# A change to a kernel

A Trainium2 kernel in raw Bass for eight cores. Each change is traced through the code before it is run; then its result is given, and at the end why.

## The inputs

From the reference program:

~~~python
kernel_name = 'mk_conv_seq_d2_conv_nchw64_r2_8c1685'
~~~

The reference program's inputs, by name, type and shape, before any split over the cores:

~~~text
x: float32 [32, 32, 32, 32]
L0_conv_pe_g: float32 [32]
L0_conv_pe_b: float32 [32]
L0_conv_norm1_g: float32 [2, 32]
L0_conv_norm1_b: float32 [2, 32]
L0_conv_qkv_w: float32 [2, 32, 96]
L0_conv_qkv_b: float32 [2, 96]
L0_conv_proj_w: float32 [2, 32, 32]
L0_conv_proj_b: float32 [2, 32]
L0_conv_rpb: float32 [2, 225, 8]
L0_conv_norm2_g: float32 [2, 32]
L0_conv_norm2_b: float32 [2, 32]
L0_conv_fc1_w: float32 [2, 32, 64]
L0_conv_fc1_b: float32 [2, 64]
L0_conv_fc2_w: float32 [2, 64, 32]
L0_conv_fc2_b: float32 [2, 32]
L1_conv_Wg: float32 [16, 32]
L1_conv_bg: float32 [16]
L1_conv_Wz: float32 [32, 16]
L1_conv_bz: float32 [32]
~~~

## The kernel

This version passes the check below. Parts that the changes do not touch are left out, as marked.

~~~python
import itertools
from contextlib import ExitStack
import numpy as np
import concourse.bass as bass
from concourse import mybir
F32 = mybir.dt.float32
F32R = mybir.dt.float32r
ACT = mybir.ActivationFunctionType
ALU = mybir.AluOpType
AX_X = mybir.AxisListType.X
P = 128
CORES = 8
C, SIDE = 32, 32
QUAD = P // C
IMGS = QUAD
TOK = SIDE * SIDE
WS, SHIFT, NH = 8, 4, 8
HD = C // NH
WTOK = WS * WS
SCALE = HD ** -0.5
HID = 2 * C
CI = C // 2
EPS = 1e-5
HALF = 512
HALVES = TOK // HALF
UNITS0 = (SIDE // WS) * (SIDE // (2 * WS))
GCOL = 32
def shape_constants():
# ... lines 29 to 42 left out
    cols["onehot"] = np.tile(np.eye(WTOK, dtype=f), (2, 2))
# ... lines 44 to 63 left out
    for t, differ in enumerate((dx, dy, dx | dy)):
        mask[:, t] = np.tile(np.where(differ, f(-100), f(0)), (2, 1))
# ... lines 66 to 70 left out
    cols["den"] = np.tile(p[:, None] % 32 == CI, (1, C)).astype(f)
    return beside(cols)
def beside(cols):
    at, spans = 0, {}
    for name, a in cols.items():
        spans[name] = (at, at + a.shape[1])
        at += a.shape[1]
    return np.concatenate(list(cols.values()), 1), spans
def window_pairs():
    y, x = np.divmod(np.arange(WTOK), WS)
    return (y[:, None] - y[None] + WS - 1) * (2 * WS - 1) + x[:, None] - x[None] + WS - 1
def lay_out(w):
    f = np.float32
    def images(a):
        return np.tile(a.reshape(C, -1), (QUAD, 1))
    cols = {"pe_g": images(w["pe_g"]), "pe_b": images(w["pe_b"])}
    for b in range(2):
        for name, key, at in (("n1g", "norm1_g", 0), ("n1b", "norm1_b", 0), ("n2g", "norm2_g", 0), ("n2b", "norm2_b", 0),
                              ("qb", "qkv_b", 0), ("kb", "qkv_b", C), ("vb", "qkv_b", 2 * C), ("pb", "proj_b", 0),
                              ("f2b", "fc2_b", 0), ("f1b0_", "fc1_b", 0), ("f1b1_", "fc1_b", C)):
# ... lines 91 to 110 left out
def build(nc, x, consts, spans, weights, places, biases, out):
    ctx = ExitStack()
    with ctx:
        def sb(name, shape, dt=F32, where=ctx):
            return where.enter_context(nc.sbuf_tensor(name, shape, dt))
        def sem(name):
            return ctx.enter_context(nc.semaphore(name))
        ps = ctx.enter_context(nc.psum_tensor("ps", [P, 8, HALF], F32))
# ... lines 119 to 121 left out
        def const(name):
            return cst[:, spans[name][0]:spans[name][1]]
# ... lines 124 to 127 left out
        def v(name):
            return wts[:, places[name][0]:places[name][1]]
# ... lines 130 to 142 left out
        def fold(blk, c):
            return folds[:, blk, c:c + 1]
# ... lines 145 to 152 left out
        hi4 = sb("hi4", [P, TOK], F32R)
        lo4 = sb("lo4", [P, TOK], F32R)
        lop = sb("lop", [P, QUAD, TOK], F32R)
        rop = sb("rop", [P, QUAD, TOK], F32R)
        m16 = sb("m16", [P, 2, 8, 2])
        m8 = sb("m8", [P, 2, 4])
        cr = sb("cr", [4, 2, P], F32R)
        ys = sb("ys", [P, 2, HALF])
        nd2 = sb("nd2", [P, 2, 2 * P])
        rcp = sb("rcp", [P, 2, P])
        tmp = sb("tmp", [P, 2, P])
        res = sb("res", [P, 2, P // SIDE, SIDE])
        sq = sb("sq", [P, HALVES, HALF])
        sd = sb("sd", [P, HALVES, P])
        rs = sb("rs", [P, HALVES, P])
        warm = sb("warm", [P, 16])
        ge = sb("ge", [P, 2, 2, HALF])
        qm = sb("qm", [P, 2, 4, 2, WTOK], F32R)
        kbx = sb("kbx", [P, 2, 4, NH, WTOK], F32R)
        kd = sb("kd", [P, 2, 4, 2, WTOK])
        qx = sb("qx", [P, 2, 4, NH, WTOK])
        ind = sb("ind", [64, 4, P], F32R)
        vx = sb("vx", [P, 2, 4, NH, 32])
        hn = sb("hn", [P, TOK])
        hs = sb("hs", [P, 2, P])
        q32 = sb("q32", [P, 2, 2, WTOK])
        k32 = sb("k32", [P, 2, 2, WTOK])
        mxx = sb("mxx", [64, 2, NH, WTOK], F32R)
        mneg = sb("mneg", [P, 2, 32])
        ex = sb("ex", [P, 2, 4, HALF])
        e3 = ex[:].rearrange("p b t n -> p (b t) n")
        nd = sb("nd", [P, 2, 4, WTOK])
        rden = sb("rden", [P, 2, 4, WTOK])
# ... lines 186 to 195 left out
        (s_cen, s_kept, s_sq, s_var, s_sd, s_rstd, s_bc, s_norm, s_aff, s_f1, s_gelu, s_f2, s_mres) = [
            [sem(f"s_{n}{h}") for h in range(HALVES)]
            for n in "cen kept sq var sd rstd bc norm aff f1 gelu f2 mres".split()]
        (a_hs, a_qk, a_v, a_q32, a_k32, a_qm, a_kb, a_kd, a_qx, a_vx, a_mx, a_red, a_mt, a_mxx, a_s, a_exp,
         a_pv, a_nd, a_den, a_rden, a_ots, a_pr, a_res, a_kbd) = [sem("a_" + n) for n in (
             "hs qk v q32 k32 qm kb kd qx vx mx red mt mxx s exp pv nd den rden ots pr res kbd".split())]
        (n_hi, n_lo, n_mx, n_red, n_m8, n_mt, n_cr, n_g, n_gv, n_s, n_exp, n_pv, n_y, n_z, n_nd, n_rcp, n_tmp,
         n_res, n_zero) = [sem("n_" + n) for n in (
             "hi lo mx red m8 mt cr g gv s exp pv y z nd rcp tmp res zero".split())]
        n_ops = [sem(f"n_ops{i}") for i in range(QUAD)]
        n_c = [sem(f"n_c{u}") for u in range(HALVES * IMGS)]
        n_first = [sem(f"n_first{n}") for n in range(2)]
        n_xq = [sem(f"n_xq{u}") for u in range(HALVES * IMGS)]
        n_out = [sem(f"n_out{n}") for n in range(2)]
        def after(eng, signal, count):
            if count > 0:
                eng.wait_ge(signal, count)
        def units(n, body):
            for i in range(n):
                body(i // 2, i % 2, lambda off: 0 <= i + off < n)
        varsel = const("varsel")
        spread = const("spread").rearrange("p (t n) -> p t n", t=QUAD)
        def half_cols(t, h):
            return t[:, h * HALF:(h + 1) * HALF]
        def turned(h):
            first = h * HALF + SHIFT * SIDE
            count = min(HALF, TOK - first)
            return [(first, count, 0)] + [(0, HALF - count, count)] * (count < HALF)
        def token_half(n, h):
            return turned(h) if n == 4 else [(h * HALF, HALF, 0)]
        def norm_banks(n, h):
            if h == 0 and n in (2, 4):
                return 1, 1, 1
            if (n, h) == (3, 1):
                return 6, 1, 1
            return 2 * h, 2 * h + 1, 4 + h
        def pcen(n, h):
            return ps[:, norm_banks(n, h)[0], :]
        def pvar(n, h):
            return ps[:, norm_banks(n, h)[1], 0:P]
        def pbc(n, h):
            return ps[:, norm_banks(n, h)[2], :]
        def centred(pe, n, h, src):
            for first, count, to in token_half(n, h):
                mm = nc.tensor.matmul(pcen(n, h)[:, to:to + count], centre, src[:, first:first + count], start=True, stop=True)
            mm.then_inc(s_cen[h], 1)
        def variances(pe, n, h):
            pe.wait_ge(s_sq[h], n + 1)
            for t in range(QUAD):
                mm = nc.tensor.matmul(pvar(n, h)[C * t:C * t + C], varsel, sq[:, h, t * P:(t + 1) * P],
                                      start=True, stop=True)
            mm.then_inc(s_var[h], 1)
        def factors(pe, n, h):
            pe.wait_ge(s_rstd[h], n + 1)
            for t in range(QUAD):
                mm = nc.tensor.matmul(pbc(n, h)[:, t * P:(t + 1) * P], spread[:, t], rs[:, h], start=True, stop=True)
            mm.then_inc(s_bc[h], 1)
        def keep_clock(bank, n):
            for _ in range(n):
                nc.tensor.matmul(ps[:, bank, 0:P], centre, centre, start=True, stop=True)
        def squares(act, n, h):
            act.wait_ge(s_cen[h], n + 1)
            nc.scalar.activation(sq[:, h], pcen(n, h), ACT.Square).then_inc(s_sq[h], 1)
        def deviations(act, n, h):
            act.wait_ge(s_var[h], n + 1)
            nc.scalar.activation(sd[:, h], pvar(n, h), ACT.Sqrt, bias=const("eps")).then_inc(s_sd[h], 1)
        def kept(act, n, h, dst):
            act.wait_ge(s_cen[h], n + 1)
            nc.scalar.activation(half_cols(dst, h), pcen(n, h), ACT.Copy).then_inc(s_kept[h], 1)
        def invert(dve, n, h):
            dve.wait_ge(s_sd[h], n + 1)
            nc.vector.reciprocal(rs[:, h], sd[:, h]).then_inc(s_rstd[h], 1)
        def normalised(dve, n, h, dst):
            dve.wait_ge(s_bc[h], n + 1)
            dve.wait_ge(s_kept[h], n + 1)
            nc.vector.tensor_tensor(half_cols(dst, h), half_cols(dst, h), pbc(n, h), ALU.mult).then_inc(s_norm[h], 1)
        def embedded(dve, h):
            dve.wait_ge(s_norm[h], 1)
            nc.vector.tensor_scalar(half_cols(xa, h), half_cols(xa, h), v("pe_g"), v("pe_b"),
                                    ALU.mult, ALU.add).then_inc(s_aff[h], 1)
        loads = itertools.count()
        def table(func):
            n = next(loads)
            nc.scalar.activation(warm[:, n:n + 1], const("eps"), func)
        def expand(pe, blk, h):
            pe.wait_ge(s_norm[h], 2 * blk + 3)
            for f in range(2):
                nc.tensor.matmul(ps[:, 2 * h + f, :], w1[:, blk, f].rearrange("p a b -> p (a b)"),
                                 half_cols(hn, h), start=True, stop=True).then_inc(s_f1[h], 1)
        def gelu(act, blk, h, f):
            act.wait_ge(s_f1[h], 2 * blk + f + 1)
            nc.scalar.activation(ge[:, h, f, :], ps[:, 2 * h + f, :], ACT.Gelu,
                                 bias=fold(blk, 4 + f)).then_inc(s_gelu[h], 1)
        def contract(pe, blk, h):
            pe.wait_ge(s_gelu[h], 2 * blk + 2)
            for f in range(2):
                mm = nc.tensor.matmul(ps[:, 4 + h, :], w2[:, blk, f].rearrange("p a b -> p (a b)"), ge[:, h, f, :],
                                      start=(f == 0), stop=(f == 1))
            mm.then_inc(s_f2[h], 1)
        def mlp_residual(dve, blk, h):
            dve.wait_ge(s_f2[h], blk + 1)
            bank = ps[:, 4 + h, :]
            if blk == 1:
                for first, count, to in turned(h):
                    own = xb[:, first:first + count]
                    op = nc.vector.scalar_tensor_tensor(own, bank[:, to:to + count], v("f2b1"), own, ALU.add, ALU.add)
                op.then_inc(s_mres[h], 1)
                return
            bank, from_rows, to_rows = [t.rearrange("p (y x) -> p y x", x=SIDE) for t in (bank, half_cols(xa, h), half_cols(xb, h))]
            for x0, x1, tx in ((SHIFT, SIDE, 0), (0, SHIFT, SIDE - SHIFT)):
                op = nc.vector.scalar_tensor_tensor(to_rows[:, :, tx:tx + x1 - x0], bank[:, :, x0:x1], v("f2b0"),
                                                    from_rows[:, :, x0:x1], ALU.add, ALU.add)
            op.then_inc(s_mres[h], 1)
        def strip(blk, it):
            if blk == 0:
                return [(0, WS, WS * it)]
            if it < SIDE // WS - 1:
                return [(0, WS, WS * it + SHIFT)]
            return [(0, SHIFT, SIDE - SHIFT), (SHIFT, SHIFT, 0)]
# ... lines 315 to 321 left out
        def bias_loads(u):
            return 16 * ((2, 2) if u < UNITS0 else (4, 6) if u < 2 * UNITS0 - 2 else (6, 10))[u % 2]
        def bias_query_loads(u):
            return 16 * ((0, 0) if u < UNITS0 else (2, 4) if u < 2 * UNITS0 - 2 else (4, 8))[u % 2]
        def pairs(tile, b, a):
            return tile[:, b].rearrange("p (w a) x n -> p w a x n", a=2)[:, :, a]
        def half_of(blk, u):
            return (u % UNITS0 // 2) // 2 if blk == 0 else min(u % UNITS0 // 2, 1)
        def att_tensor(pe, u0, n, mlp, ahead, src):
            blk = u0 // n
            def values(u, b, queries):
                pe.wait_ge(a_hs, u + 1)
                pe.wait_ge(a_q32, queries)
                after(pe, a_vx, u)
                for w in range(2):
                    for j in range(2):
                        mm = nc.tensor.matmul(ps[64 * j:64 * j + 64, 0, P + 64 * w:P + 64 * w + 64],
                                              hs[:, b, 64 * w:64 * w + 64], wv[:, u // UNITS0, j].rearrange("p a c -> p (a c)"),
                                              start=True, stop=True)
                mm.then_inc(a_v, 1)
            def queries_keys(u, b):
                pe.wait_ge(a_hs, u + 1)
                after(pe, a_q32, u)
                after(pe, a_k32, u)
                after(pe, a_vx, u - 1)
                nc.tensor.matmul(ps[:, 0, 0:P], wq[:, u // UNITS0].rearrange("p i c -> p (i c)"), hs[:, b, :], start=True, stop=True)
                nc.tensor.matmul(ps[:, 1, 0:P], wk[:, u // UNITS0].rearrange("p i c -> p (i c)"), hs[:, b, :],
                                 start=True, stop=True).then_inc(a_qk, 1)
            def max_scores(u, b, t):
                if t == 0:
                    pe.wait_ge(a_qm, u + 1)
                    pe.wait_ge(a_kb, u + 1)
                    after(pe, s_biask[b], bias_query_loads(u))
                after(pe, a_red, 4 * u + t - 1)
                nc.tensor.matmul(ps[:, 2 + t % 2, :], qm[:, b, t].rearrange("p j n -> p (j n)"),
                                 kbx[:, b, t].rearrange("p h m -> p (h m)"), start=True, stop=True).then_inc(a_mx, 1)
            def max_rows(u, b):
                pe.wait_ge(a_red, 4 * u + 4)
                after(pe, a_res, u - 2)
                after(pe, a_rden, u - 1)
                for j in range(2):
                    mm = nc.tensor.matmul(ps[32 * j:32 * j + 32, 7, 0:64], mneg[:, b, :],
                                          ident[:, 64 * j:64 * j + 64], start=True, stop=True)
                mm.then_inc(a_mt, 1)
            def exp_scores(u, b, t):
# ... lines 367 to 376 left out
                nc.tensor.matmul(o, ind[:, t], mxx[:, b].rearrange("p h n -> p (h n)"),
                                 start=False, stop=True).then_inc(a_s, 1)
            def sums(u, b):
                pe.wait_ge(a_exp, 4 * u + 4)
                pe.wait_ge(a_vx, u + 1)
                after(pe, a_nd, u)
                for t in range(4):
                    for e in range(2):
                        for g in range(4):
                            h = 2 * g + e
                            mm = nc.tensor.matmul(ps[32 * g:32 * g + 32, 6, 64 * t:64 * t + 64], vx[:, b, t, h, :],
                                                  ex[:, b, t, WTOK * h:WTOK * h + WTOK], start=(e == 0), stop=(e == 1))
                mm.then_inc(a_pv, 1)
            def denominators(u, b):
                pe.wait_ge(a_nd, u + 1)
                after(pe, a_res, u)
                nc.tensor.matmul(pdn, const("shift"), nd[:, b].rearrange("p t n -> p (t n)"),
                                 start=True, stop=True).then_inc(a_den, 1)
            def project(u, b, later):
                pe.wait_ge(a_ots, u + 1)
                if later:
                    pe.wait_ge(a_mxx, u + 3)
                for a in range(2):
                    mm = nc.tensor.matmul(ppr[64 * a:64 * a + 64], wp[:, u // UNITS0].rearrange("p j c -> p (j c)"),
                                          ots[:, b].rearrange("p (w a) n -> p w a n", a=2)[:, :, a], start=True, stop=True)
                mm.then_inc(a_pr, 1)
# ... lines 403 to 473 left out
        def att_scalar(act, u0, n, mlp, ahead):
            blk = u0 // n
            def queries(u, b):
                act.wait_ge(a_qk, u + 1)
                after(act, a_qm, u - 1)
                after(act, a_qx, u - 1)
                nc.scalar.activation(q32[:, b], pq, ACT.Identity, bias=fold(u // UNITS0, 0)).then_inc(a_q32, 1)
            def max_queries(u, b):
                act.wait_ge(a_q32, u + 1)
                after(act, a_mx, 4 * u - 4)
                for a in range(2):
                    for j in range(2):
                        r = slice(64 * a + C * j, 64 * a + C * j + C)
                        op = nc.scalar.activation(pairs(qm, b, a)[r, :, j], q32[r, b], ACT.Copy)
                op.then_inc(a_qm, 1)
            def exp_keys(u, b):
                act.wait_ge(a_k32, u + 1)
                after(act, a_s, 4 * u - 4)
                for a in range(2):
                    for j in range(2):
                        r = slice(64 * a + C * j, 64 * a + C * j + C)
                        op = nc.scalar.activation(pairs(kd, b, a)[r, :, j], k32[r, b], ACT.Copy)
                op.then_inc(a_kd, 1)
            def exps(u, b, t):
                after(act, a_pv, u - 1)
                act.wait_ge(a_s, 4 * u + t + 1)
                nc.scalar.activation(ex[:, b, t, :], ps[:, 4 + t % 2, :], ACT.Exp).then_inc(a_exp, 1)
            def values(u, b):
                act.wait_ge(a_v, u + 1)
# ... lines 503 to 511 left out
            def sums_copy(u, b):
                act.wait_ge(a_pv, u + 1)
                after(act, a_ots, u - 1)
                nc.scalar.activation(nd[:, b].rearrange("p t n -> p (t n)"), po, ACT.Copy).then_inc(a_nd, 1)
# ... lines 516 to 558 left out
        def att_vector(dve, u0, n, tokens, mlp, ahead):
            rows = tokens[:].rearrange("p (y x) -> p y x", x=SIDE)
            blk = u0 // n
            def keys(u, b):
                dve.wait_ge(a_qk, u + 1)
                after(dve, a_kd, u - 1)
                after(dve, a_kb, u - 1)
                nc.vector.tensor_scalar(k32[:, b], pk, fold(u // UNITS0, 1), None, ALU.add).then_inc(a_k32, 1)
            def spread(u, b, a):
                if a == 0:
                    dve.wait_ge(a_q32, u + 1)
                    after(dve, a_s, 4 * u - 4)
                r = slice(64 * a, 64 * a + 64)
                op = nc.vector.tensor_tensor(
                    pairs(qx, b, a)[r], q32[r, b].unsqueeze(2).broadcast_to([64, 2, NH, WTOK]),
                    head8[r].unsqueeze(1).unsqueeze(3).broadcast_to([64, 2, NH, WTOK]), ALU.mult)
                if a == 1:
                    op.then_inc(a_qx, 1)
            def first_keys(u):
                dve.wait_ge(a_k32, u + 1)
                after(dve, a_mx, 4 * u)
                r = slice(64, P)
                nc.vector.tensor_tensor(
                    pairs(kbx, 0, 1)[r], k32[r, 0].unsqueeze(2).broadcast_to([64, 2, NH, WTOK]),
                    head8[r].unsqueeze(1).unsqueeze(3).broadcast_to([64, 2, NH, WTOK]), ALU.mult).then_inc(a_kbd, 1)
            def maxima(u, b, t):
                if t == 0:
                    after(dve, a_mt, u - 1)
                dve.wait_ge(a_mx, 4 * u + t + 1)
                nc.vector.tensor_reduce(mneg[:, b, NH * t:NH * t + NH],
                                        ps[:, 2 + t % 2, :].rearrange("p (h m) -> p h m", h=NH), AX_X, ALU.max,
                                        negate=True).then_inc(a_red, 1)
            def max_spread(u, b):
                dve.wait_ge(a_mt, u + 1)
                after(dve, a_s, 4 * u - 4)
                nc.vector.tensor_tensor(mxx[:, b], pmt.unsqueeze(1).broadcast_to([64, NH, WTOK]),
                                        const("hsel")[0:64].unsqueeze(2).broadcast_to([64, NH, WTOK]),
                                        ALU.mult).then_inc(a_mxx, 1)
            def reciprocals(u, b):
                dve.wait_ge(a_den, u + 1)
                after(dve, a_ots, u - 1)
                nc.vector.reciprocal(rden[:, b].rearrange("p t n -> p (t n)"), pdn).then_inc(a_rden, 1)
            def residual(u, b, it):
                dve.wait_ge(a_pr, u + 1)
                for w in range(2):
                    window = ppr[:, w, :].rearrange("p (r s) -> p r s", s=WS)
                    for r, count, y in strip(blk, it):
                        at = rows[:, y:y + count, 16 * b + 8 * w:16 * b + 8 * w + 8]
                        op = nc.vector.scalar_tensor_tensor(at, window[:, r:r + count], fold(blk, 3), at,
                                                            ALU.add, ALU.add)
                op.then_inc(a_res, 1)
# ... lines 610 to 658 left out
        def att_pool(pool, u0, n, normed, norm, between):
# ... lines 660 to 682 left out
            def normalise(u, b, spreads):
                pool.wait_ge(a_kb, spreads)
                pool.wait_ge(a_rden, u + 1)
                pool.wait_ge(a_nd, u + 1)
                nc.gpsimd.tensor_tensor(ots[:, b], nd[:, b], rden[:, b], ALU.mult).then_inc(a_ots, 1)
            stage(u0, 0, 0)
            stage(u0 + 1, 1, 0)
# ... lines 690 to 709 left out
        def settle(dve, op):
            set_steps[0] += 1
            op.then_inc(s_set, 1)
            dve.wait_ge(s_set, set_steps[0])
        def pool_settle(pool, op):
            pool_steps[0] += 1
            op.then_inc(p_set, 1)
            pool.wait_ge(p_set, pool_steps[0])
        def pfold(blk):
            return ps[:, 6 + blk, 0:64]
        def fold_product(blk, to, w, vector):
            for i in range(QUAD):
                mm = nc.tensor.matmul(pfold(blk)[C * i:C * i + C, to:to + 1], w, vector, start=True, stop=True)
            return mm
        def fold_tensor(blk):
            nc.tensor.matmul(pfold(blk)[:, 16:16 + C], const("sel")[0:C, :], v(f"rp{blk}")[0:C, :], start=True, stop=True)
            for c in range(3):
                fold_product(blk, c, v(f"rq{blk}")[0:C, c * C:(c + 1) * C], v(f"n1b{blk}")[0:C])
            for f in range(2):
                mm = fold_product(blk, 4 + f, v(f"r1{blk}")[0:C, f * C:(f + 1) * C], v(f"n2b{blk}")[0:C])
            mm.then_inc(s_foldmm, 1)
        def fold_values(pe, blk):
            pe.wait_ge(s_fold, blk + 1)
            fold_product(blk, 8, v(f"rp{blk}")[0:C, :], folds[0:C, blk, 2:3]).then_inc(s_foldmm, 1)
        def fold_vector(dve, blk):
            dve.wait_ge(s_foldmm, blk + 1)
            for j in range(2):
                nc.vector.tensor_scalar(wp[:, blk, j, :], pfold(blk)[:, 16:16 + C], const("jsel")[:, j:j + 1], None, ALU.mult)
            nc.vector.tensor_scalar(fold(blk, 0), pfold(blk)[:, 0:1], v(f"qb{blk}"), SCALE, ALU.add, ALU.mult)
            for c, name in ((1, "kb"), (2, "vb"), (4, "f1b0_"), (5, "f1b1_")):
                op = nc.vector.tensor_scalar(fold(blk, c), pfold(blk)[:, c:c + 1], v(f"{name}{blk}"), None, ALU.add)
            op.then_inc(s_fold, 1)
        def fold_last(dve, blk):
            dve.wait_ge(s_foldmm, blk + 3)
            nc.vector.tensor_scalar(fold(blk, 3), pfold(blk)[:, 8:9], v(f"pb{blk}"), None, ALU.add).then_inc(s_fold, 1)
# ... lines 745 to 761 left out
        def attention_zeros(pool):
            pool_settle(pool, nc.gpsimd.memset(vx[:].rearrange("p b t h e -> p (b t h e)"), 0.0))
            for j in range(2):
                for e in range(2):
                    at = 16 + 8 * e + HD * j
                    op = nc.gpsimd.memset(vx[64 * j:64 * j + 64].rearrange("p b t (g e) c -> p (b t) g e c", e=2)
                                          [:, :, :, e, at:at + HD], 1.0)
            return op
# ... lines 770 to 781 left out
        def bias_masked(kind, table):
            to = (bmq if table == 0 else bmk)[:, kind]
            if kind == 3:
                return nc.gpsimd.tensor_copy(to, bm1[:, table])
            return nc.gpsimd.tensor_tensor(
                to, bm1[:, table], mask[:, kind].unsqueeze(1).broadcast_to([P, NH, WTOK]), ALU.add)
        def bias_by_query(act):
            act.wait_ge(s_bq0, 32)
            for a in range(2):
                other = slice(64 - 64 * a, 128 - 64 * a)
                op = nc.scalar.activation(
                    kbx[other].rearrange("p b (w a) h m -> p (b w) a (h m)", a=2)[:, :, a],
                    bq0[other].unsqueeze(1).broadcast_to([64, 4, NH * WTOK]), ACT.Copy)
            op.then_inc(s_bk0, 1)
        def bias_rows(sp, tile, signal, table, b, ws, rows):
            for a in range(2):
                other = slice(64 - 64 * a, 128 - 64 * a)
                to = tile[other].rearrange("p b (w a) h m -> p b a w (h m)", a=2)[:, b, a, ws]
                biases_of = rows(other, table).unsqueeze(1).broadcast_to([64, ws.stop - ws.start, NH * WTOK])
                if tile is kbx:
                    to, biases_of = to.bitcast(F32), biases_of.bitcast(F32)
                sp.dma_start(to, biases_of).then_inc(signal[b], 16)
        def value_weights(pool):
            pool_settle(pool, nc.gpsimd.tensor_tensor(wg1[:], v("wg"), const("gone"), ALU.add))
            pool_settle(pool, nc.gpsimd.tensor_copy(wghi[:], wg1[:]))
            pool_settle(pool, nc.gpsimd.tensor_tensor(wglo[:], wg1[:], wghi[:].bitcast(F32), ALU.subtract))
            gp = const("gpart")
            nc.gpsimd.tensor_scalar(wgt[:], wghi[:].bitcast(F32), gp[:, 0:1], 0.0, ALU.mult, ALU.add)
            pool_settle(pool, nc.gpsimd.tensor_scalar(wgu[:], wglo[:].bitcast(F32), gp[:, 1:2], 0.0, ALU.mult, ALU.add))
            nc.gpsimd.tensor_tensor(gw[:], wgt[:], wgu[:], ALU.add).then_inc(s_gw, 1)
        def split(dve, h):
            dve.wait_ge(s_mres[h], 2)
            for first, count, to in turned(h):
                at = h * HALF + to
                op = nc.vector.tensor_copy(hi4[:, at:at + count], xb[:, first:first + count])
            op.then_inc(n_hi, 1)
            dve.wait_ge(n_hi, h + 1)
            for first, count, to in turned(h):
                at = h * HALF + to
                op = nc.vector.tensor_tensor(lo4[:, at:at + count], xb[:, first:first + count],
                                             hi4[:, at:at + count].bitcast(F32), ALU.subtract)
            op.then_inc(n_lo, 1)
        BLOCKS = TOK // P
        PARTS = HALVES * IMGS
        LEAD = 16
        SCORES = BLOCKS * PARTS
        QUEUED = BLOCKS // 2
        ROWS_AT, VALUES_AT = 10, 12
        SUMS_LAG, COPY_AT, FINISH_AT = 3, 11, 16
        STEPS = SCORES + LEAD + FINISH_AT + 4
        py = ps[:, 6, :]
        pnum, pden = ps[:, 7, 0:P], ps[:, 7, P:2 * P]
        pg = ps[:, 7, 2 * P:4 * P].rearrange("p (m c) -> p m c", m=BLOCKS)
        pm = ps[0:QUEUED, 7, 2 * P:3 * P]
        AHEAD = QUEUED
        def block_and_half(m):
            s = m % (2 * BLOCKS)
            return (s % QUEUED, s // QUEUED) if m < BLOCKS else (s // 2, s % 2)
        def one_of(step, every, count):
            i, rest = divmod(step, every)
            return i if rest == 0 and 0 <= i < count else None
        def scores(out, lhs, rhs, i, nb, h):
            return nc.tensor.matmul(out, lhs[:, i, nb * P:(nb + 1) * P], rhs[:, i, h * HALF:(h + 1) * HALF],
                                    start=True, stop=True)
        def first_operands(copy, h, which, signal):
            at = slice(h * HALF, (h + 1) * HALF)
            for dst, n, part in which:
                op = copy(dst[C * n:C * n + C, 0, at], part[0:C, at].bitcast(F32))
            op.then_inc(signal, 1)
        def nl_tensor(pe):
            def max_scores(m):
                i, s = divmod(m, 2 * BLOCKS)
                if s == 0:
                    pe.wait_ge(n_ops[i], OPERANDS)
                if m in (AHEAD, BLOCKS):
                    for signal in n_first:
                        pe.wait_ge(signal, 1 + m // BLOCKS)
                after(pe, n_red, m - 2)
                scores(ps[:, m % 3, :], lop[0:P - 1], rop[0:P - 1], i, *block_and_half(m)).then_inc(n_mx, 1)
            def max_scores_ahead(m):
                if m == 2:
                    pe.wait_ge(s_gelu[1], 4)
                max_scores(m)
            def max_rows(u):
                pe.wait_ge(n_m8, u + 1)
                after(pe, n_cr, u)
                after(pe, n_gv, (u + 1) // 2)
                after(pe, n_nd, u - 2)
                nc.tensor.transpose(pm, m8[:, u % 2, :], ident).then_inc(n_mt, 1)
            def values(i):
                pe.wait_ge(n_cr, 2 * i + 1)
                for m in range(BLOCKS):
                    mm = nc.tensor.matmul(pg[:, m, :], lop[:, i, m * P:(m + 1) * P], gw[:], start=True, stop=True)
                mm.then_inc(n_g, 1)
            def exp_scores(e):
                u, nb = divmod(e, BLOCKS)
                if nb == 0:
                    pe.wait_ge(n_c[u], 16)
                after(pe, n_exp, e - 2)
                scores(ps[:, 3 + e % 3, :], lop, rop, u // 2, nb, u % 2).then_inc(n_s, 1)
            def sums(u, q):
                pe.wait_ge(n_exp, BLOCKS * u + QUEUED * (q + 1))
                if q == 0:
                    pe.wait_ge(n_gv, u // 2 + 1)
                    after(pe, n_y, u)
                for s in range(QUEUED):
                    nb = QUEUED * q + s
                    mm = nc.tensor.matmul(py[C * s:C * s + C, :], gv[:, u // 2 % 2, nb, :], e3[:, nb, :],
                                          start=(q == 0), stop=(q == 1))
                mm.then_inc(n_pv, 1)
            def finish(u):
                pe.wait_ge(n_y, u + 1)
                if u % 2 == 0:
                    pe.wait_ge(n_gv, min(u // 2 + 2, IMGS))
                pe.wait_ge(n_cr, min(u + 3, PARTS))
                after(pe, n_nd, u)
                for o, w in ((pnum, v("wz")), (pden, const("den"))):
                    for q in range(QUAD):
                        mm = nc.tensor.matmul(o[C * q:C * q + C, :], w, ys[:, u % 2, q * P:(q + 1) * P],
                                              start=True, stop=True)
                mm.then_inc(n_z, 1)
            def rest():
                for step in range(STEPS):
                    e = step - LEAD
                    if AHEAD <= step < SCORES:
                        max_scores(step)
                    if AHEAD <= step < LEAD:
                        keep_clock(6, 1)
                    if 0 <= e < SCORES:
                        exp_scores(e)
                    if (q := one_of(e - SUMS_LAG - QUEUED + 1, QUEUED, 2 * PARTS)) is not None:
                        sums(q // 2, q % 2)
                    if (u := one_of(step - ROWS_AT, BLOCKS, PARTS)) is not None:
                        max_rows(u)
                    if (i := one_of(step - VALUES_AT, 2 * BLOCKS, IMGS)) is not None:
                        values(i)
                    if (u := one_of(e - FINISH_AT, BLOCKS, PARTS)) is not None:
                        finish(u)
            return max_scores_ahead, rest
        def add_tokens(engine, u):
            t = tmp[:, u % 2, :].rearrange("p (y x) -> p y x", x=SIDE)
            own = xq[:, u, :].rearrange("p (y x) -> p y x", x=SIDE)
            for x0, x1 in ((0, SIDE - SHIFT), (SIDE - SHIFT, SIDE)):
                tx = (x0 + SHIFT) % SIDE
                op = engine.tensor_tensor(res[:, u % 2, :, tx:tx + x1 - x0], t[:, :, x0:x1], own[:, :, x0:x1], ALU.add)
            return op
        def nl_vector(dve):
            def maxima(m):
                i, s = divmod(m, 2 * BLOCKS)
                nb, half = block_and_half(m)
                dve.wait_ge(n_mx, m + 1)
                nc.vector.tensor_reduce(m16[:, i % 2, nb, half:half + 1], ps[:, m % 3, :], AX_X,
                                        ALU.max).then_inc(n_red, 1)
                if s % BLOCKS == BLOCKS - 1:
                    u = m // BLOCKS
                    dve.wait_ge(n_red, m + 1)
                    after(dve, n_mt, u - 1)
                    blocks = slice(QUEUED * (u % 2), QUEUED * (u % 2) + QUEUED)
                    nc.vector.tensor_reduce(m8[:, u % 2, :], m16[:, i % 2, blocks], AX_X, ALU.max,
                                            negate=True).then_inc(n_m8, 1)
            def invert_sums(u, part):
                at = part * P // 2
                if part == 0:
                    dve.wait_ge(n_nd, u + 1)
                    after(dve, n_tmp, u - 1)
                nc.vector.reciprocal(rcp[:, u % 2, at:at + P // 2], nd2[:, u % 2, P + at:P + at + P // 2])\
                    .then_inc(n_rcp, 1)
            def finish_last(u):
                dve.wait_ge(n_z, u + 1)
                after(dve, n_tmp, u - 1)
                nc.vector.reciprocal(rcp[:, u % 2, :], pden).then_inc(n_rcp, 1)
                dve.wait_ge(n_rcp, 2 * u + 1)
                dve.wait_ge(n_res, u)
                nc.vector.tensor_tensor(tmp[:, u % 2, :], pnum, rcp[:, u % 2, :], ALU.mult).then_inc(n_tmp, 1)
                dve.wait_ge(n_tmp, u + 1)
                dve.wait_ge(n_xq[u], 16 * QUAD)
                dve.wait_ge(n_out[u % 2], 16 * QUAD * (u // 2))
                add_tokens(nc.vector, u).then_inc(n_res, 1)
            def rest():
                split(dve, 1)
                dve.wait_ge(n_lo, 2)
                for part in ((rop, 2, lo4),), ((lop, 1, lo4), (lop, 2, hi4)):
                    first_operands(nc.vector.tensor_copy, 1, part, n_first[0])
                for step in range(AHEAD - 1, STEPS):
                    if step < SCORES:
                        maxima(step)
                    for part in range(2):
                        if (u := one_of(step - LEAD - FINISH_AT - 1 - 2 * part, BLOCKS, PARTS - 1)) is not None:
                            invert_sums(u, part)
                finish_last(PARTS - 1)
            return maxima, rest
        def nl_scalar(act):
            def shift_rows(u):
                act.wait_ge(n_mt, u + 1)
                nc.scalar.activation(cr[:, u % 2, :], pm, ACT.Copy).then_inc(n_cr, 1)
            def copy_values(i):
                act.wait_ge(n_g, i + 1)
                after(act, n_pv, 4 * (i - 1))
                nc.scalar.activation(gv[:, i % 2], pg, ACT.Copy).then_inc(n_gv, 1)
            def copy_sums(u):
                act.wait_ge(n_pv, 2 * u + 2)
                after(act, n_z, u - 1)
                nc.scalar.activation(ys[:, u % 2, :], py, ACT.Copy).then_inc(n_y, 1)
            def copy_result(u):
                act.wait_ge(n_z, u + 1)
                after(act, n_tmp, u - 1)
                nc.scalar.activation(nd2[:, u % 2, :], ps[:, 7, 0:2 * P], ACT.Copy).then_inc(n_nd, 1)
            act.wait_ge(n_hi, 2)
            for part in ((rop, 0, hi4), (rop, 1, hi4)), ((lop, 0, hi4),):
                first_operands(lambda out, at: nc.scalar.activation(out, at, ACT.Copy), 1, part, n_first[1])
            for step in range(STEPS):
                e = step - LEAD
                if 0 <= e < SCORES:
                    act.wait_ge(n_s, e + 1)
                    after(act, n_pv, e // QUEUED - 1)
                    nc.scalar.activation(e3[:, e % BLOCKS, :], ps[:, 3 + e % 3, :], ACT.Exp).then_inc(n_exp, 1)
                if (u := one_of(step - ROWS_AT, BLOCKS, PARTS)) is not None:
                    shift_rows(u)
                if (i := one_of(step - VALUES_AT, 2 * BLOCKS, IMGS)) is not None:
                    copy_values(i)
                if (u := one_of(e - COPY_AT, BLOCKS, PARTS)) is not None:
                    copy_sums(u)
                if (u := one_of(e - FINISH_AT, BLOCKS, PARTS - 1)) is not None:
                    copy_result(u)
        def nl_pool(pool):
            def finish(u):
                pool.wait_ge(n_rcp, 2 * u + 2)
                after(pool, n_res, u - 1)
                nc.gpsimd.tensor_tensor(tmp[:, u % 2, :], nd2[:, u % 2, 0:P], rcp[:, u % 2, :], ALU.mult).then_inc(n_tmp, 1)
                pool.wait_ge(n_tmp, u + 1)
                pool.wait_ge(n_xq[u], 16 * QUAD)
                after(pool, n_out[u % 2], 16 * QUAD * (u // 2))
                add_tokens(nc.gpsimd, u).then_inc(n_res, 1)
            for u in range(PARTS - 1):
                finish(u)
        OPERANDS = 6 * 16
        ROWS = P // SIDE
        def image_rows(u, q):
            return ((u % 2) * HALF // SIDE + ROWS * q + SHIFT) % SIDE
        def nl_sync(sp):
            def operands(i, at=slice(0, TOK)):
                r = slice(C * i, C * i + C)
                for dst, parts in ((lop, (hi4, lo4, hi4)), (rop, (hi4, hi4, lo4))):
                    for n, part in enumerate(parts):
                        sp.dma_start(dst[C * n:C * n + C, i, at].bitcast(F32), part[r, at].bitcast(F32)).then_inc(n_ops[i], 16)
            def shift_row(u):
                sp.wait_ge(n_cr, u + 1)
                h = u % 2
                sp.dma_start(rop[P - 1:P, u // 2, h * HALF:(h + 1) * HALF].bitcast(F32), cr[:, u % 2, :].bitcast(F32))\
                    .then_inc(n_c[u], 16)
            def beside(u):
                i = u // 2
                for q in range(QUAD):
                    y = image_rows(u, q)
                    sp.dma_start(xq[C * q:C * q + C, u, :], xb[C * i:C * i + C, y * SIDE:y * SIDE + P]).then_inc(n_xq[u], 16)
            def store(u):
                sp.wait_ge(n_res, u + 1)
                for q in range(QUAD):
                    y = image_rows(u, q)
                    sp.dma_start(out[u // 2, :, y:y + ROWS, :], res[C * q:C * q + C, u % 2]).then_inc(n_out[u % 2], 16)
            sp.wait_ge(n_lo, 1)
            operands(0, slice(0, HALF))
            for i in range(IMGS - 1):
                beside(2 * i)
            sp.wait_ge(n_lo, 2)
            operands(1)
            shift_row(0)
# ... lines 1049 to 1060 left out
        TOTAL = 2 * UNITS0
        FIRST_CONSTS = spans["img4"][0]
        CONST_LOADED = 16
        FOLDED = 4
        @block.sync
        def _(sp):
            sp.dma_start(cst[:, 0:FIRST_CONSTS], consts[:, 0:FIRST_CONSTS]).then_inc(s_const, 16)
            sp.dma_start(wts[:], weights).then_inc(s_wts, 16)
            sp.dma_start(cst[:, FIRST_CONSTS:], consts[:, FIRST_CONSTS:]).then_inc(s_rest, 16)
            for b in range(2):
                bias_rows(sp, qx, s_biasq, 1, b, slice(0, 2), lambda other, n: biases[0, n])
# ... lines 1072 to 1074 left out
            def masked(kind):
                def rows(other, n):
                    table = bmq[other, kind] if n == 0 else bm1[other, 1] if kind == PLAIN else bmk[other, kind]
                    return table.rearrange("p h m -> p (h m)")
                return rows
            RIGHT, BELOW, BOTH, PLAIN = range(4)
            tiles = ((kbx, s_biask, a_mx), (qx, s_biasq, a_s))
            sp.wait_ge(p_mask, 7)
            for n, (tile, signal, used) in enumerate(tiles):
                sp.wait_ge(used, 4 * UNITS0)
                bias_rows(sp, tile, signal, n, 0, slice(0, 2), masked(PLAIN))
                bias_rows(sp, tile, signal, n, 1, slice(0, 1), masked(PLAIN))
                bias_rows(sp, tile, signal, n, 1, slice(1, 2), masked(RIGHT))
            for b in range(2):
                for n, (tile, signal, used) in enumerate(tiles):
                    sp.wait_ge(used, 4 * (TOTAL - 3 + b))
                    if b == 0:
                        bias_rows(sp, tile, signal, n, 0, slice(0, 2), masked(BELOW))
# ... lines 1093 to 1096 left out
            for n in range(2):
                sp.wait_ge(n_out[n], 16 * QUAD * PARTS // 2)
        @block.gpsimd
        def _(pool):
# ... lines 1101 to 1120 left out
            def rows_beside(u):
                tile, i = ((lop, 1.0), (rop, 0.0))[u % 2], u // 2
                if i < IMGS:
                    pool.wait_ge(a_kb, min(UNITS0 + u + 3, 2 * UNITS0))
                    pool.wait_ge(a_hs, min(UNITS0 + u + 4, 2 * UNITS0))
                    pool.wait_ge(a_ots, UNITS0 + max(u - 1, 0))
                    nc.gpsimd.memset(tile[0][3 * C:P, i].bitcast(F32), tile[1]).then_inc(n_zero, 1)
                    pool.wait_ge(n_zero, u + 1)
            att_pool(pool, UNITS0, UNITS0, xa, 3, rows_beside)
            nl_pool(pool)
        @block.tensor
        def _(pe):
# ... lines 1133 to 1189 left out
            centred(pe, 4, 1, xb)
            variances(pe, 4, 1)
            keep_clock(7, 5)
            factors(pe, 4, 1)
            keep_clock(7, 3)
            expand(pe, 1, 1)
            pe.wait_ge(n_zero, 2 * IMGS)
            pe.wait_ge(s_gw, 1)
            max_scores_ahead, rest = nl_tensor(pe)
            for m in range(AHEAD - 1):
                max_scores_ahead(m)
            contract(pe, 1, 1)
            max_scores_ahead(AHEAD - 1)
            keep_clock(7, 10)
            rest()
        @block.scalar
        def _(act):
            x_q = x.rearrange("i c h w -> (i c) (h w)")
            for h in range(HALVES):
                act.dma_start(half_cols(xa, h), x_q[:, h * HALF:(h + 1) * HALF]).then_inc(s_x[h], 16)
            for r in range(2):
                act.dma_start(bq0[64 * r:64 * r + 64], biases[0, 0]).then_inc(s_bq0, 16)
# ... lines 1212 to 1259 left out
        def _(dve):
# ... lines 1261 to 1280 left out
            def second_half(step):
                if step == 0:
                    normalised(dve, 2, 1, hn)
                elif step == 1:
                    mlp_residual(dve, 0, 1)
                elif step == 2:
                    invert(dve, 3, 1)
                else:
                    normalised(dve, 3, 1, xa)
            att_vector(dve, UNITS0, UNITS0, xb, 4, second_half)
            split(dve, 0)
            invert(dve, 4, 1)
            normalised(dve, 4, 1, hn)
            maxima_ahead, rest = nl_vector(dve)
            for m in range(AHEAD - 1):
                maxima_ahead(m)
            mlp_residual(dve, 1, 1)
            rest()
def kernel(**inputs):
    import concourse.bacc as bacc
    from concourse.bass_utils import run_bass_kernel_spmd
    nc = bacc.Bacc("TRN2", target_bir_lowering=False, num_devices=CORES)
    consts, spans = shape_constants()
    repeated = {}
    def give(name, a):
        a = np.ascontiguousarray(a)
        repeated[name] = a
        return nc.dram_tensor(name, a.shape, mybir.dt.from_np(a.dtype), kind="ExternalInput").ap()
    images = np.ascontiguousarray(inputs["x"]).reshape(CORES, IMGS, C, SIDE, SIDE)
    x = nc.dram_tensor("x_dram", [IMGS, C, SIDE, SIDE], F32, kind="ExternalInput").ap()
# ... lines 1311 to 1315 left out
    out = nc.dram_tensor("out_dram", [IMGS, C, SIDE, SIDE], F32, kind="ExternalOutput").ap()
# ... lines 1317 to 1321 left out
~~~

## The check

Each version is built for the chip and then run in the instruction-level simulator with its race detector on. The run must end, and the outputs must be finite and agree with the reference within bounds. A version can fail by a data race, a semaphore race, a deadlock, NaN or inf, wrong values, a read of memory that it has not written, or a refusal by the build. The simulator fills memory that was never written with NaN and refuses most reads of bytes that still belong to an earlier tile.

## Change 1, to the kernel above

~~~diff
--- before.py
+++ after.py
@@ -169,6 +169,7 @@
         ge = sb("ge", [P, 2, 2, HALF])
         qm = sb("qm", [P, 2, 4, 2, WTOK], F32R)
         kbx = sb("kbx", [P, 2, 4, NH, WTOK], F32R)
+        hx = kbx[:].rearrange("p b t h m -> p (b t h m)").rearrange("p (i n) -> p i n", i=IMGS)
         kd = sb("kd", [P, 2, 4, 2, WTOK])
         qx = sb("qx", [P, 2, 4, NH, WTOK])
         ind = sb("ind", [64, 4, P], F32R)
@@ -205,6 +206,8 @@
         n_ops = [sem(f"n_ops{i}") for i in range(QUAD)]
         n_c = [sem(f"n_c{u}") for u in range(HALVES * IMGS)]
         n_first = [sem(f"n_first{n}") for n in range(2)]
+        n_hx = [sem(f"n_hx{i}") for i in range(IMGS)]
+        n_hx_late = sem("n_hx_late")
         n_xq = [sem(f"n_xq{u}") for u in range(HALVES * IMGS)]
         n_out = [sem(f"n_out{n}") for n in range(2)]
         def after(eng, signal, count):
@@ -827,16 +830,18 @@
         SCORES = BLOCKS * PARTS
         QUEUED = BLOCKS // 2
         ROWS_AT, VALUES_AT = 10, 12
-        SUMS_LAG, COPY_AT, FINISH_AT = 3, 11, 16
+        SUMS_LAG, COPY_AT, FINISH_AT = 3, 11, 14
+        GROUP = 4
         STEPS = SCORES + LEAD + FINISH_AT + 4
         py = ps[:, 6, :]
         pnum, pden = ps[:, 7, 0:P], ps[:, 7, P:2 * P]
         pg = ps[:, 7, 2 * P:4 * P].rearrange("p (m c) -> p m c", m=BLOCKS)
         pm = ps[0:QUEUED, 7, 2 * P:3 * P]
-        AHEAD = QUEUED
+        AHEAD = GROUP
         def block_and_half(m):
             s = m % (2 * BLOCKS)
             return (s % QUEUED, s // QUEUED) if m < BLOCKS else (s // 2, s % 2)
+        top_parts = ((lop, rop), (rop, rop), (lop, lop), (hx, hx))
         def one_of(step, every, count):
             i, rest = divmod(step, every)
             return i if rest == 0 and 0 <= i < count else None
@@ -849,21 +854,44 @@
                 op = copy(dst[C * n:C * n + C, 0, at], part[0:C, at].bitcast(F32))
             op.then_inc(signal, 1)
         def nl_tensor(pe):
-            def max_scores(m):
+            def max_score(m):
+                i = m // (2 * BLOCKS)
+                t = m % GROUP
+                nb, h = block_and_half(m)
+                r = slice(C * t, C * t + C)
+                lhs, rhs = top_parts[t]
+                nc.tensor.matmul(ps[:, t, :], lhs[r, i, nb * P:(nb + 1) * P], rhs[r, i, h * HALF:(h + 1) * HALF],
+                                 start=True, stop=True).then_inc(n_mx, 1)
+            def max_group(g):
+                m = GROUP * g
                 i, s = divmod(m, 2 * BLOCKS)
                 if s == 0:
                     pe.wait_ge(n_ops[i], OPERANDS)
+                    pe.wait_ge(n_hx[i], 16)
                 if m in (AHEAD, BLOCKS):
                     for signal in n_first:
                         pe.wait_ge(signal, 1 + m // BLOCKS)
-                after(pe, n_red, m - 2)
-                scores(ps[:, m % 3, :], lop[0:P - 1], rop[0:P - 1], i, *block_and_half(m)).then_inc(n_mx, 1)
-            def max_scores_ahead(m):
-                if m == 2:
+                    pe.wait_ge(n_hx_late, 1)
+                for t in range(GROUP):
+                    if m >= BLOCKS:
+                        if t % 2 == 0:
+                            pe.wait_ge(n_red, m - GROUP + t + 2)
+                    else:
+                        after(pe, n_red, m - GROUP + t + 1)
+                    max_score(m + t)
+            def max_scores_ahead(ms):
+                if ms[0] == 0:
+                    pe.wait_ge(n_ops[0], OPERANDS)
+                    pe.wait_ge(n_hx[0], 16)
+                else:
                     pe.wait_ge(s_gelu[1], 4)
-                max_scores(m)
+                for m in ms:
+                    max_score(m)
             def max_rows(u):
-                pe.wait_ge(n_m8, u + 1)
+                if u == 0:
+                    pe.wait_ge(n_m8, 1)
+                else:
+                    pe.wait_ge(n_red, BLOCKS * u + BLOCKS)
                 after(pe, n_cr, u)
                 after(pe, n_gv, (u + 1) // 2)
                 after(pe, n_nd, u - 2)
@@ -877,8 +905,8 @@
                 u, nb = divmod(e, BLOCKS)
                 if nb == 0:
                     pe.wait_ge(n_c[u], 16)
-                after(pe, n_exp, e - 2)
-                scores(ps[:, 3 + e % 3, :], lop, rop, u // 2, nb, u % 2).then_inc(n_s, 1)
+                after(pe, n_exp, e - 1)
+                scores(ps[:, 4 + e % 2, :], lop, rop, u // 2, nb, u % 2).then_inc(n_s, 1)
             def sums(u, q):
                 pe.wait_ge(n_exp, BLOCKS * u + QUEUED * (q + 1))
                 if q == 0:
@@ -903,8 +931,8 @@
             def rest():
                 for step in range(STEPS):
                     e = step - LEAD
-                    if AHEAD <= step < SCORES:
-                        max_scores(step)
+                    if AHEAD <= step < SCORES and step % GROUP == 0:
+                        max_group(step // GROUP)
                     if AHEAD <= step < LEAD:
                         keep_clock(6, 1)
                     if 0 <= e < SCORES:
@@ -926,19 +954,23 @@
                 op = engine.tensor_tensor(res[:, u % 2, :, tx:tx + x1 - x0], t[:, :, x0:x1], own[:, :, x0:x1], ALU.add)
             return op
         def nl_vector(dve):
-            def maxima(m):
-                i, s = divmod(m, 2 * BLOCKS)
+            def first_maxima(m):
                 nb, half = block_and_half(m)
                 dve.wait_ge(n_mx, m + 1)
-                nc.vector.tensor_reduce(m16[:, i % 2, nb, half:half + 1], ps[:, m % 3, :], AX_X,
+                nc.vector.tensor_reduce(m16[:, 0, nb, half:half + 1], ps[:, m % GROUP, :], AX_X,
                                         ALU.max).then_inc(n_red, 1)
-                if s % BLOCKS == BLOCKS - 1:
-                    u = m // BLOCKS
-                    dve.wait_ge(n_red, m + 1)
-                    after(dve, n_mt, u - 1)
-                    blocks = slice(QUEUED * (u % 2), QUEUED * (u % 2) + QUEUED)
-                    nc.vector.tensor_reduce(m8[:, u % 2, :], m16[:, i % 2, blocks], AX_X, ALU.max,
+                if m == BLOCKS - 1:
+                    dve.wait_ge(n_red, BLOCKS)
+                    nc.vector.tensor_reduce(m8[:, 0, :], m16[:, 0, 0:QUEUED], AX_X, ALU.max,
                                             negate=True).then_inc(n_m8, 1)
+            def maxima(m):
+                u, s = divmod(m, BLOCKS)
+                dve.wait_ge(n_mx, m + 2)
+                after(dve, n_mt, u - 1)
+                t = m % GROUP
+                nc.vector.tensor_reduce(m8[:, u % 2, s // 2:s // 2 + 1],
+                                        ps[:, t:t + 2, :].rearrange("p t n -> p (t n)"), AX_X, ALU.max,
+                                        negate=True).then_inc(n_red, 2)
             def invert_sums(u, part):
                 at = part * P // 2
                 if part == 0:
@@ -960,16 +992,20 @@
             def rest():
                 split(dve, 1)
                 dve.wait_ge(n_lo, 2)
-                for part in ((rop, 2, lo4),), ((lop, 1, lo4), (lop, 2, hi4)):
+                for part in ((lop, 2, hi4),), ((rop, 2, lo4), (lop, 1, lo4)):
                     first_operands(nc.vector.tensor_copy, 1, part, n_first[0])
-                for step in range(AHEAD - 1, STEPS):
-                    if step < SCORES:
+                first_maxima(2)
+                first_maxima(3)
+                for step in range(AHEAD, STEPS):
+                    if step < BLOCKS:
+                        first_maxima(step)
+                    elif step < SCORES and step % 2 == 0:
                         maxima(step)
                     for part in range(2):
                         if (u := one_of(step - LEAD - FINISH_AT - 1 - 2 * part, BLOCKS, PARTS - 1)) is not None:
                             invert_sums(u, part)
                 finish_last(PARTS - 1)
-            return maxima, rest
+            return first_maxima, rest
         def nl_scalar(act):
             def shift_rows(u):
                 act.wait_ge(n_mt, u + 1)
@@ -994,7 +1030,7 @@
                 if 0 <= e < SCORES:
                     act.wait_ge(n_s, e + 1)
                     after(act, n_pv, e // QUEUED - 1)
-                    nc.scalar.activation(e3[:, e % BLOCKS, :], ps[:, 3 + e % 3, :], ACT.Exp).then_inc(n_exp, 1)
+                    nc.scalar.activation(e3[:, e % BLOCKS, :], ps[:, 4 + e % 2, :], ACT.Exp).then_inc(n_exp, 1)
                 if (u := one_of(step - ROWS_AT, BLOCKS, PARTS)) is not None:
                     shift_rows(u)
                 if (i := one_of(step - VALUES_AT, 2 * BLOCKS, IMGS)) is not None:
@@ -1012,6 +1048,8 @@
                 pool.wait_ge(n_xq[u], 16 * QUAD)
                 after(pool, n_out[u % 2], 16 * QUAD * (u // 2))
                 add_tokens(nc.gpsimd, u).then_inc(n_res, 1)
+            pool.wait_ge(n_hi, 2)
+            nc.gpsimd.tensor_copy(hx[3 * C:P, 0, HALF:TOK], hi4[0:C, HALF:TOK].bitcast(F32)).then_inc(n_hx_late, 1)
             for u in range(PARTS - 1):
                 finish(u)
         OPERANDS = 6 * 16
@@ -1024,6 +1062,7 @@
                 for dst, parts in ((lop, (hi4, lo4, hi4)), (rop, (hi4, hi4, lo4))):
                     for n, part in enumerate(parts):
                         sp.dma_start(dst[C * n:C * n + C, i, at].bitcast(F32), part[r, at].bitcast(F32)).then_inc(n_ops[i], 16)
+                sp.dma_start(hx[3 * C:P, i, at].bitcast(F32), hi4[r, at].bitcast(F32)).then_inc(n_hx[i], 16)
             def shift_row(u):
                 sp.wait_ge(n_cr, u + 1)
                 h = u % 2
@@ -1196,10 +1235,9 @@
             pe.wait_ge(n_zero, 2 * IMGS)
             pe.wait_ge(s_gw, 1)
             max_scores_ahead, rest = nl_tensor(pe)
-            for m in range(AHEAD - 1):
-                max_scores_ahead(m)
+            max_scores_ahead((0, 1))
             contract(pe, 1, 1)
-            max_scores_ahead(AHEAD - 1)
+            max_scores_ahead((2, 3))
             keep_clock(7, 10)
             rest()
         @block.scalar
@@ -1292,7 +1330,7 @@
             invert(dve, 4, 1)
             normalised(dve, 4, 1, hn)
             maxima_ahead, rest = nl_vector(dve)
-            for m in range(AHEAD - 1):
+            for m in range(2):
                 maxima_ahead(m)
             mlp_residual(dve, 1, 1)
             rest()
~~~

### Trace

1. Hunks in order.
- `hx`: an F32R view of `kbx`, 2·4·8·64 = 4096 elements read as 4 images × 1024.
- New semaphores: `n_hx[0..3]` and `n_hx_late`.
- Constants: `FINISH_AT` 16→14, `GROUP = 4`, `AHEAD = GROUP`, and `top_parts`.
- PE maxima: four K=32 matmuls into banks 0..3, with new waits. `max_rows` waits on `n_red` for u≥1.
- Exp scores move to banks 4 and 5, wait `e - 1`; ACT reads the same banks.
- DVE: `first_maxima` for m<8, then a two-bank `maxima` at even m with `then_inc(n_red, 2)`. The order of `first_operands` changes.
- Pool: a copy into `hx` image 0, second half. SP: one more DMA per `operands`.
- Callers: PE issues (0, 1), contract, (2, 3); DVE issues 0 and 1 ahead.

2. What do the four matmuls multiply? `operands` puts `(hi4, lo4, hi4)` in `lop` and `(hi4, hi4, lo4)` in `rop`. For t=0, lop and rop rows 0..31 are both hi. For t=1, rop rows 32..63 are hi. For t=2, lop rows 64..95 are hi. For t=3, hx rows 96..127 are hi. Every score is hi·hi, without the cross terms. Is that a wrong value? The maximum only feeds `cr`, the shift row of rop, and the same shift enters numerator and denominator through `e3`. A small error in it cancels. The exp scores still use all of lop and rop.

3. Are the tiles legal? Lhs and rhs share start partition 0, 32, 64 or 96, the row positions the Trainium skill on the TensorEngine lists. It warns, on PSUM, that different row tiles must not write one bank at once. Here tile t always writes bank t, so four concurrent tiles hit four banks. N=512 fp32 fills exactly one bank.

4. Who still owns `kbx` when `hx` is written? SP writes after `sp.wait_ge(n_lo, 1)`; DVE raises it in `split(dve, 0)`, after `att_vector`, whose `maxima` waited `a_mx` up to 4u+t+1 for u=15, t=3, i.e. 64. PE had waited `a_kb` and `s_biask` before those matmuls. `bias_query_loads` gives 4·16 for u=14 and 8·16 for u=15. The printed loads to b=0 are 2+2 = 4; to b=1 they are 4 plus a left-out part, consistent with 8. Prior writes and reads are therefore ordered. Pool's copy waits `n_hi` 2, later still on DVE.

5. Is each byte of hx written before it is read? Image 0 columns 0..511: the DMA with `operands(0, slice(0, HALF))`, awaited by `n_hx[0]` 16. Columns 512..1023: the Pool copy, awaited by `n_hx_late` at m=4 and m=8. Images 1..3: `n_hx[i]` 16 at s=0. `operands(1)` is printed; calls for 2 and 3 are in left-out lines of nl_sync, but the existing `n_ops[i]` wait of 96 needs the same function called. The Pool copy goes from partitions 0..31 to 96..127 as SBUF to SBUF. The Trainium skill says a core serves its own 16 partitions in ordinary compute and does not say whether a partition-shifted copy is refused; this stays a small risk.

6. `n_first` order. m=4..7 use nb 0..3 and h=1: lhs columns 0..511, rhs columns 512..1023. Needed: rop 0 and rop 1 (ACT's first increment), lop 2 (DVE's first increment after the swap), hx late. The wait is ≥1 on each. m=8 is nb=4, h=0; lhs needs lop 0 from ACT's second increment, and the wait is ≥2. Then rop 2 and lop 1 are also ready for `values` at step 12 and exp at step 16. The swap matches.

7. Bank reuse by hand. m=4: the waits are n_red ≥ 1, 2, 3, 4 for banks 0..3, matching `first_maxima(0..3)`. m=8: t=0 waits 6 (maxima 4 and 5), t=2 waits 8. m=12: t=0 waits 10; `maxima(8)` moved it 8→10. m=32: 30 and 32, met by maxima(28) and maxima(30). m=60: 58 and 60. DVE waits `n_mx` m+2 before reading banks t and t+1, so both are written, and PE's next writes there are held back. While DVE reads 0 and 1, PE may write only 2 and 3.

8. `then_inc(n_red, 2)`: is a step of two permitted? The Trainium skill gives compute semaphores as going up by 1, without describing a refusal of a larger amount. The counts are right if 2 is taken. This is the second open legality point.

9. m8. For m≥8, pair (m, m+1) has nb = (m%16)//2 with h = 0 and 1, so one 1024-wide reduce yields the row maximum. m=8: u=1, writes m8[:,1,0], block 4. m=16: u=2, m8[:,0,0], image 1 block 0, after `n_mt` ≥ 1, when the transpose of u=0 has read. `max_rows(u)` waits `n_red` 8u+8: u=1 gives 16, reached by maxima(14); u=7 gives 64, reached by maxima(62). For u=0 the m16 path waits n_red 8, then `n_m8` 1.

10. Ahead banks. m=0 and 1 use banks 0 and 1, as before. m=2 and 3 use banks 2 and 3, where expand(1,1) wrote; `pe.wait_ge(s_gelu[1], 4)` covers both gelu reads. Bank 5 holds contract(1,1), read by mlp_residual(1,1); exp e=1 writes it at step 17, after `n_first[0]`, which DVE raises later. Bank 4's reader finished before `split(dve, 0)`, which waits `s_mres[0]` 2 and leads to n_ops.

11. Exp with two banks: e reuses the bank of e−2, and `n_exp` ≥ e−1 means e−2 is read. Can it lock? ACT e=8 needs n_pv 1, given by sums at e=6; ACT e=12 needs n_pv 2, given at e=10. PE e=14 needs n_exp 13, hence ACT e=12. No cycle.

12. `FINISH_AT = 14` and bank 7. finish(v) runs at step 30+8v. Before it come max_rows(v+2) at 26+8v (waited by `n_cr` v+3) and, for even v, values at 28+8v (waited by `n_gv` v//2+2). The next max_rows(v+3) at 34+8v waits n_nd v+1, so ACT's read is over. After finish(1) at 38, max_rows(4) at 42 precedes values(2) at 44. copy_sums(0) is at step 27, before finish(0). DVE's inversions fall at 31 and 33, waiting on n_nd from ACT's step 30; PE reaches finish(0) needing only n_red 24 from max_rows(2) and groups already fed by maxima up to 26. The last, finish(7), is step 86 < STEPS = 98. Pool and SP get results earlier; the store order in nl_sync is left out, and earlier results cannot add a wait.

13. Deadlock at the start: Pool's `n_hi` 2 wait needs DVE past mlp_residual(1,1). That needs contract(1,1), which needs `s_gelu[1]` 4, ahead scores 0 and 1, and waits Pool met inside att_pool (`n_zero` 8) and before. DVE takes first_maxima(2) and (3) after the copies, and PE has issued them without needing n_first. No cycle.

14. Weighing: no race, unmet count or unwritten read was found. The riskiest access is `hx` over `kbx`, closed by `sp.wait_ge(n_lo, 1)` behind DVE's `a_mx` waits. What remains is possible refusal of the increment by 2 or of Pool's shifted copy. The forecast is a pass.

Verdict before the run: it passes the check (chance of passing: 83 in 100).

### Result

The version passed the check. It also gave the right result on a Trainium2 chip.

## Why change 1 passed

A near version failed with a data race:

~~~text
PsumBankConflict: PSUM bank conflict (core 0): Activation READ(ps) and the earlier PE WRITE(ps) both use PSUM bank 4, partitions 0-31, and nothing orders them: the earlier instruction is PE instruction #1153 and engine Activation is only synchronized with PE instructions through #1151.
Prior Instruction I-2343 :  PE Matmult out=[dt.float32@ps_set+2048:[[4096, 128], [1, 512]]] in=[dt.float32r@rop_set:[[4096, 128], [1, 512]], dt.float32r@lop_set+256:[[4096, 128], [1, 128]]] start_tensor_calc=True stop_tensor_calc=True tile_size=(128, 128) tile_position=(0, 0)  update:S[n_s]++1
[cut]
~~~

From that version to this one:

~~~diff
--- before.py
+++ after.py
@@ -906,5 +906,5 @@
                 if nb == 0:
                     pe.wait_ge(n_c[u], 16)
-                after(pe, n_exp, e - 2)
+                after(pe, n_exp, e - 1)
                 scores(ps[:, 4 + e % 2, :], lop, rop, u // 2, nb, u % 2).then_inc(n_s, 1)
             def sums(u, q):
~~~

The easiest break is the exp score buffer. It shrinks from three banks to two: `ps[:, 4 + e % 2, :]`, so score e overwrites the bank of score e−2. PE may write only after ACT has raised `n_exp` for e−2, which is a count of e−1. `after(pe, n_exp, e - 1)` demands exactly that.

The near version kept `e - 2`, which proves only that e−3 was read. That was right with `3 + e % 3` in the kernel before the change, where e overwrites the bank of e−3.

The message fits e=2. The PE output starts at `ps_set+2048`, which is 4·512 and so bank 4. The lhs offset 256 is block 2. At e=2 the near wait is `after(pe, n_exp, 0)`, which executes nothing. ACT is ordered through #1151, likely score 0, while #1153 is score 2. The Activation read is likely exp 0; the message does not print it.

The deciding rule comes from the message and the Trainium skill on PSUM: PE and ACT must be ordered on one bank and quadrant. The maxima banks 0 to 3 hold by the `n_red` waits, and `hx` over `kbx` by `sp.wait_ge(n_lo, 1)` and, on Pool, `pool.wait_ge(n_hi, 2)`.

The trace in hindsight. The forecast was right. Step 11 decided it, stating that `n_exp` ≥ e−1 means e−2 is read; the near run shows what the smaller count costs. The last step ranked `hx` as riskiest, and that access was sound, but the near failure lay in the exp banks. The pass settles the doubts of steps 5 and 8: the build and simulator take Pool's copy from partitions 0..31 to 96..127 and `then_inc(n_red, 2)`, and the chip result was right with both. Steps 4, 5 and 12 leaned partly on left-out lines: the remaining bias loads, the `operands` calls for images 2 and 3, and the store order.

To carry over. When a ring of PSUM banks shrinks from three to two, recount the producer's wait on its reader: with a counter that starts at 0, writing item e into a ring of N banks needs e − N + 1 finished reads.
